# A change to a kernel

A Trainium2 kernel in raw Bass. Each change is traced through the code before it is run; then its result is given, and at the end why.

## The inputs

From the reference program:

~~~python
kernel_name = 'mk_decoder_postln_d1_seqx_r2_c735e5'
~~~

The reference program's inputs, by name, type and shape:

~~~text
x: float32 [16, 224, 512]
ctx_1024: float32 [16, 750, 512]
L0_attn_Wq: float32 [32, 32]
L0_attn_Wk: float32 [32, 32]
L0_attn_Wv: float32 [32, 32]
L0_attn_Wu: float32 [512, 512]
L0_attn_bu: float32 [512]
L0_xattn_Wq: float32 [512, 512]
L0_xattn_bq: float32 [512]
L0_xattn_Wk: float32 [512, 512]
L0_xattn_bk: float32 [512]
L0_xattn_Wv: float32 [512, 512]
L0_xattn_bv: float32 [512]
L0_ffn_wf: float32 [512, 512]
L0_ffn_uf: float32 [512, 512]
L0_ffn_bf: float32 [512]
L0_ffn_wi: float32 [512, 512]
L0_ffn_ui: float32 [512, 512]
L0_ffn_bi: float32 [512]
L0_ffn_wc: float32 [512, 512]
L0_ffn_uc: float32 [512, 512]
L0_ffn_bc: float32 [512]
L0_ffn_wo: float32 [512, 512]
L0_ffn_uo: float32 [512, 512]
L0_ffn_bo: float32 [512]
L0_ffn_in_c: float32 [512]
~~~

## The kernel

This version passes the check below. Parts that the changes do not touch are left out, as marked.

~~~python
from contextlib import ExitStack
from dataclasses import dataclass
import numpy as np
import concourse.bass as bass
from concourse import mybir
F32 = mybir.dt.float32
F32R = mybir.dt.float32r
BF16 = mybir.dt.bfloat16
U16 = mybir.dt.uint16
ALU = mybir.AluOpType
ACT = mybir.ActivationFunctionType
AX = mybir.AxisListType
B, T, D = 16, 224, 512
H, C = 16, 32
TC = 2
R = T // TC
KC = D // 128
# ... lines 18 to 20 left out
G = 4
# ... lines 22 to 24 left out
def wait(eng, sem, value):
    if not (isinstance(value, int) and value <= 0):
        eng.wait_ge(sem, value)
def within(n, end):
    return not isinstance(n, int) or 0 <= n < end
def load_weight(sp, buffer, landed, dram):
    sp.dma_start(buffer[:], dram.rearrange("(k p) e -> p k e", p=128)).then_inc(landed, 16)
def self_attention(nc, io, x1, raw, raw_in, shared, banks):
    with ExitStack() as ctx:
        def sb(name, shape, dt=F32):
            return ctx.enter_context(nc.sbuf_tensor("a_" + name, shape, dt))
        def sem(name):
            return ctx.enter_context(nc.semaphore("a_" + name))
        identity = shared.identity
        identity_b = sb("identity_b", [R, R], BF16)
        mask = sb("mask", [R, 2, R], BF16)
        wq4 = sb("wq4", [C, G, C])
        wk4 = sb("wk4", [C, G, C])
        a_diag = sb("a_diag", [128, 128])
        wv_diag = sb("wv_diag", [128, 128])
# ... lines 45 to 54 stand in the diff
        zs = sb("zs", [128, NG, T])
        nmax = sb("nmax", [R, 2, TC, G])
        rsum = sb("rsum", [R, 2, TC, G])
        rinv = sb("rinv", [R, 2, TC, G])
        p0, p1 = shared.p0, shared.p1
        pt0 = sb("pt0", [R, 2, G, T])
        pt1 = sb("pt1", [R, 2, G, R])
        yt_hi = sb("yt_hi", [128, 2, NG, T], F32R)
        yt_lo = sb("yt_lo", [128, 2, NG, T], F32R)
        r = sb("r", [R, TC, D])
        stats = sb("stats", [R, TC, 6])
        mv = sb("mv", [R, TC, 2])
        veps = sb("veps", [R, TC, 1])
        mhalf = shared.mhalf
        rstd = sb("rstd", [R, TC, 1])
        xn = sb("xn", [R, TC, D])
        ps_s, ps_t, ps_w, ps_z = banks[:, 0:G, :], banks[:, G:G + 2, :], banks[:, G + 2, :], banks[:, G + 3, :]
        bk_all = shared.bk_all
        ones = sb("ones", [128, R])
        bq = sb("bq", [128, KC, 1])
        bk = sb("bk", [128, KC, 1])
        const_ready = sem("const_ready")
        bias_in = sem("bias_in")
        spread = sem("spread")
        job_mm = sem("job_mm")
        job_round = sem("job_round")
        job_done = sem("job_done")
        wv_round = sem("wv_round")
        w_in = sem("w_in")
        wu_in = sem("wu_in")
        diag_in = sem("diag_in")
        bu_in = sem("bu_in")
# ... lines 87 to 93 stand in the diff
        z_done = sem("z_done")
        zc_done = sem("zc_done")
        s_done = sem("s_done")
        max_done = sem("max_done")
        exp_done = sem("exp_done")
        rinv_done = sem("rinv_done")
        norm_done = sem("norm_done")
        t_done = sem("t_done")
        ptd_done = sem("ptd_done")
        pta_done = sem("pta_done")
        pv_done = sem("pv_done")
        yh_done = sem("yh_done")
        yl_done = sem("yl_done")
        wu_done = sem("wu_done")
        r_done = shared.r_done
        stats_done = sem("stats_done")
        mv_done = sem("mv_done")
# ... lines 111 to 122 left out
        WU, KB, MP = 0, KC, KC + 1
        JOBS = MP + KC
        def sync(sp):
            def columns(b, odd):
# ... lines 127 to 129 left out
                sp.dma_start(xt[:, odd, :, :], io["xt"][b].rearrange("(g p) t -> p g t", p=128)).then_inc(xt_in[odd], 16)
            def rows(b, odd):
# ... lines 132 to 134 left out
                sp.dma_start(xrow[:, odd, :, :], io["x"][b].rearrange("(c p) d -> p c d", p=R)).then_inc(xrow_in[odd], 16)
            def residual_rows(b, odd):
                if not within(b, B):
                    return
                wait(sp, r_done, TC * (b - 1))
                sp.dma_start(xres[:, odd, :, :], io["x"][b].rearrange("(c p) d -> p c d", p=R)).then_inc(xres_in[odd], 16)
            def store(b):
                if not within(b, B):
                    return
                sp.wait_ge(xn_done, TC * (b + 1))
                sp.dma_start(x1[b].rearrange("(c p) d -> p c d", p=R), xn[:]).then_inc(stored, 16)
            def step(b, odd):
                columns(b + 1, 1 - odd)
                residual_rows(b - 1, 1 - odd)
                store(b - 3)
                rows(b + 1, 1 - odd)
            columns(0, 0)
            for j in range(G):
                sp.dma_start(wq4[:, j, :], io["wq"]).then_inc(w_in, 16)
                sp.dma_start(wk4[:, j, :], io["wk"]).then_inc(w_in, 16)
            load_weight(sp, wu_raw, wu_in, io["wu_t"])
# ... lines 156 to 164 stand in the diff
            rows(0, 0)
            load_weight(sp, raw[0], raw_in[0], io["xwq"])
            columns(1, 1)
            load_weight(sp, raw[1], raw_in[1], io["xwk"])
            rows(1, 1)
            load_weight(sp, raw[2], raw_in[2], io["xwv_t"])
            sp.dma_start(shared.bv_all[:], io["xbv"].rearrange("(a d) -> a d", a=1).to_broadcast((R, D))).then_inc(shared.bv_in, 16)
            for b in range(1, 4):
                step(b, b % 2)
            with sp.Fori(2, B // 2 - 1) as i:
                for odd in range(2):
                    step(2 * i + odd, odd)
            step(B - 2, B % 2)
            sp.dma_start(shared.ct_raw[:], io["ct"][0].rearrange("(k p) t -> p k t", p=128)).then_inc(shared.ct_in, 16)
            sp.dma_start(shared.cx_raw[:], io["cx"][0].rearrange("(c p) d -> p c d", p=XR)).then_inc(shared.cx_in, 16)
            sp.wait_ge(stored, 16 * (B - 5))
            sp.dma_start(shared.x1_raw[:], x1[0].rearrange("(c p) d -> p c d", p=R)).then_inc(shared.x1_in, 16)
            step(B - 1, (B - 1) % 2)
            step(B, B % 2)
            sp.wait_ge(s_done, G * STEPS)
            sp.wait_ge(stored, 16 * 2)
            sp.dma_start(shared.x1_odd[:], x1[1].rearrange("(c p) d -> p c d", p=R)).then_inc(shared.x1_odd_in, 16)
# ... lines 187 to 193 stand in the diff
                if not within(m, PAIRS):
                    return
                wait(pe, xt_in[odd], 16 * landed)
                wait(pe, yl_done, 2 * m - 4)
                wait(pe, zc_done, m)
                mm = pe.matmul(ps_z[:, 0:2 * T], a_diag[:], xt[:, odd, 2 * j:2 * j + 2, :], start=True, stop=True)
                if isinstance(m, int) and m in ZBIAS:
                    if m == ZBIAS[0]:
                        pe.wait_ge(bias_in, 32)
                        pe.wait_ge(raw_in[1], 16)
                        pe.wait_ge(spread, KC)
                        for k in range(KC):
                            pe.matmul(ps_z[0:R, QK:QK + 1], bk_all[:, k, :], bq[:, k, :], start=(k == 0), stop=(k == KC - 1))
                    for ck in ZBIAS_PART[m]:
                        for k in range(KC):
                            mm = pe.matmul(ps_z[:, ZB + ck:ZB + ck + 1], raw[1][:, k, 128 * ck:128 * ck + 128], bq[:, k, :],
                                           start=(k == 0), stop=(k == KC - 1))
                mm.then_inc(z_done, 1)
            def s(n, m, odd, g):
# ... lines 213 to 215 left out
                for h in range(G):
                    rows = slice(C * h, C * h + C)
                    wait(pe, exp_done, G * (n - 1) + h + 1)
                    pe.matmul(ps_s[0:R, h, 0:T], zs[rows, g, R:T], xt[rows, odd, g, :], start=True, stop=False, skip_group_check=True)
                for h in range(G):
                    rows = slice(C * h, C * h + C)
                    pe.matmul(ps_s[0:R, h, T:T + R], zs[rows, g, 0:R], xt[rows, odd, g, 0:R], start=False, stop=False,
                              skip_group_check=True)
                for h in range(G):
                    pe.matmul(ps_s[0:R, h, R:T + R], identity_b[:], mask[:, :, :], start=False, stop=True,
                              skip_group_check=True).then_inc(s_done, 1)
# ... lines 227 to 237 left out
                mm.then_inc(t_done, 1)
            def pv(n, g, odd, landed, m):
                if not within(n, STEPS):
                    return
                wait(pe, ptd_done, 2 * (n + 1))
                wait(pe, pta_done, n + 1)
                wait(pe, xrow_in[odd], 16 * landed)
                wait(pe, zc_done, min(m, PAIRS) if isinstance(m, int) else m)
                wait(pe, yl_done, n)
                for h in range(G):
                    pe.matmul(ps_z[C * h:C * h + C, 0:T], xrow[:, odd, 0, 128 * g + C * h:128 * g + C * h + C], pt0[:, g % 2, h, :],
                              start=True, stop=False, skip_group_check=True)
                for h in range(G):
                    mm = pe.matmul(ps_z[C * h:C * h + C, R:T], xrow[:, odd, 1, 128 * g + C * h:128 * g + C * h + C], pt1[:, g % 2, h, :],
                                   start=False, stop=True, skip_group_check=True)
                mm.then_inc(pv_done, 1)
            def wu(b, odd, c, first, last):
# ... lines 255 to 270 stand in the diff
                if piece == 0 and j > 0:
                    pe.wait_ge(job_done, j)
                if j < KB:
                    if j == 0:
                        pe.wait_ge(wu_in, 16)
                        pe.wait_ge(diag_in, 4 * 16)
                    pe.matmul(ps_w[:, :], wv_diag[:], wu_raw[:, j, :], start=True, stop=True).then_inc(job_mm, 1)
                    return
                if j == KB:
                    if piece == 0:
                        pe.wait_ge(raw_in[0], 16)
                        pe.wait_ge(spread, KC)
                    mm = pe.matmul(ps_w[0:R, :], bk_all[:, piece, :], raw[0][:, piece, :], start=(piece == 0), stop=(piece == KC - 1))
                else:
                    dk = j - MP
                    if dk == 0 and piece == 0:
                        pe.wait_ge(raw_in[1], 16)
                    mm = pe.matmul(ps_w[:, :], raw[0][:, piece, 128 * dk:128 * dk + 128], raw[1][:, piece, :],
# ... lines 289 to 314 left out
                        i += 1
                if ck == KC - 1:
                    mm.then_inc(shared.zt_done, 1)
            def late(n):
                if n == STEPS + 1:
                    first_turn()
                if n == STEPS + 3:
                    first_zt(0)
                    first_zt(1)
                if n == STEPS + 5:
                    first_zt(2)
                    first_zt(3)
            pe.wait_ge(prep_act, 1)
            z(0, 0, 0, 1)
            def steps(i, odd):
                b = 2 * i + odd
# ... lines 331 to 341 stand in the diff
                        late(n)
                    s(n, 2 * b + g // 2, odd, g)
                    w(0, 1)
                    pv(n - 3, (g - 3) % NG, *((odd, i + 1) if g == 3 else (1 - odd, i + odd)), 2 * b + (1, 2, 2, 3)[g])
                    w(1, 2)
                    t(n - 2, (g - 2) % NG, 1)
                    w(2, 3)
                    t(n - 2, (g - 2) % NG, 2)
                    w(3, 4)
                    if g == 0:
                        z(2 * b + 1, odd, 1, i + 1)
                    if g == 2:
                        z(2 * b + 2, 1 - odd, 0, i + odd + 1)
                    w(4, 5)
                    t(n - 1, (g - 1) % NG, 0)
                    w(5, 7)
            for b in range(4):
                steps(b // 2, b % 2)
            with pe.Fori(2, B // 2 - 1) as i:
                for odd in range(2):
                    steps(i, odd)
            for b in range(B - 2, B + 2):
# ... lines 364 to 370 stand in the diff
            a.then_inc(prep_act, 1)
            def exp(n, g, heads):
                if not within(n, STEPS):
                    return
                wait(act, t_done, 3 * (n - 3))
                for h in heads:
                    wait(act, max_done, G * n + h + 1)
                    for c in (1, 0):
                        src = ps_s[0:R, h, 0:T] if c else ps_s[0:R, h, T:T + R]
                        e = act.activation((p1 if c else p0)[:, g, h, :], src, ACT.Exp, bias=nmax[:, g % 2, c, h:h + 1],
                                           accum_out=rsum[:, g % 2, c, h:h + 1])
                    e.then_inc(exp_done, 1)
            def yh(n, g, b, odd):
                if not within(n, STEPS):
                    return
                if g == 0:
# ... lines 387 to 392 stand in the diff
                wait(act, pv_done, n - 1)
                wait(act, t_done, 3 * n + 3)
                act.activation(transposed(g, 2), unit_bank(g, 2), ACT.Copy).then_inc(pta_done, 1)
            def z_copy(m, j):
                if not within(m, PAIRS):
                    return
                wait(act, z_done, m + 1)
                wait(act, s_done, 2 * G * (m - 1))
                a = act.activation(zs[:, 2 * j:2 * j + 2, :], ps_z[:, 0:2 * T], ACT.Copy)
                if isinstance(m, int) and m in ZBIAS:
                    if m == ZBIAS[0]:
                        act.activation(shared.qk_bias[:], ps_z[0:R, QK:QK + 1], ACT.Copy)
                    ck = ZBIAS_PART[m][0]
# ... lines 406 to 414 stand in the diff
                act.activation(x_hi[:, 0:2, :], ps_s[:, 0, 0:2 * T].rearrange("p (k t) -> p k t", k=2), ACT.Copy)
                act.activation(x_hi[:, 2:4, :], ps_s[:, 1, 0:2 * T].rearrange("p (k t) -> p k t", k=2), ACT.Copy).then_inc(shared.x1th_done, 1)
                act.wait_ge(shared.ct_in, 16)
                act.wait_ge(t_done, 3 * STEPS)
                for k in range(KC):
                    act.activation(shared.ct_hi[:, k, 0:TX], shared.ct_raw[:, k, :], ACT.Copy).then_inc(shared.cth_done, 1)
            def first_z():
                z_hi, _ = shared.zt_first
                act.wait_ge(shared.zt_done, 1)
                for k in range(KC):
                    a = act.activation(z_hi[:, k, :], ps_s[:, 2 + k // 2, (k % 2) * T:(k % 2) * T + T], ACT.Identity,
                                       bias=shared.zbias[:, k:k + 1])
                a.then_inc(shared.zth_done, 1)
            def steps(b, odd):
# ... lines 429 to 434 stand in the diff
                    pt_copy(n - 2, (g - 2) % NG)
                    if isinstance(n, int) and n == STEPS + 1:
                        first_columns()
                    if g == 0:
                        z_copy(2 * b + 1, 1)
                    if g == 2:
                        z_copy(2 * b + 2, 0)
            for b in range(4):
                steps(b, b % 2)
            with act.Fori(2, B // 2 - 1) as i:
                for odd in range(2):
                    steps(2 * i + odd, odd)
            for b in range(B - 2, B + 1):
                steps(b, b % 2)
            first_z()
        def vector(dve):
            def smax(n, g):
                if not within(n, STEPS):
                    return
                for h in range(G):
                    wait(dve, s_done, G * n + h + 1)
                    dve.tensor_reduce(nmax[:, g % 2, 1, h:h + 1], ps_s[0:R, h, 0:T], AX.X, ALU.max, negate=True)
                    dve.tensor_reduce(nmax[:, g % 2, 0, h:h + 1], ps_s[0:R, h, T:T + R], AX.X, ALU.max, negate=True)\
                       .then_inc(max_done, 1)
            def inverse(n, g):
                if not within(n, STEPS):
                    return
                wait(dve, exp_done, G * (n + 1))
                wait(dve, norm_done, 2 * (n - 1))
                dve.reciprocal(rinv[:, g % 2, :, :], rsum[:, g % 2, :, :]).then_inc(rinv_done, 1)
            def pt_copy(n, g, unit):
                if not within(n, STEPS):
                    return
# ... lines 468 to 470 left out
            def yl(n, g, odd):
# ... lines 472 to 474 left out
                dve.tensor_tensor(yt_lo[:, odd, g, :], ps_z[:, 0:T], yt_hi[:, odd, g, :], ALU.subtract).then_inc(yl_done, 1)
            def residual(b, odd, c, landed):
# ... lines 477 to 481 left out
                dve.tensor_tensor(r[:, c, :], ps_w[0:R, :], xres[:, odd, c, :], ALU.add).then_inc(r_done, 1)
            def statistics(b):
                if not within(b, B):
                    return
                for c in range(TC):
                    wait(dve, r_done, TC * b + c + 1)
                    dve.bn_stats(stats[:, c, :], r[:, c, :]).then_inc(stats_done, 1)
                for c in range(TC):
                    dve.wait_ge(prep_act, 1)
                    wait(dve, stats_done, TC * b + c + 1)
                    dve.bn_aggr(mv[:, c, :], stats[:, c, :]).then_inc(mv_done, 1)
                wait(dve, mv_done, TC * (b + 1))
                dve.tensor_scalar(veps[:, :, 0], mv[:, :, 1], EPS, None, ALU.add).then_inc(veps_done, 1)
            def norm(b):
                if not within(b, B):
                    return
                wait(dve, rstd_done, b + 1)
                wait(dve, stored, 16 * b)
# ... lines 500 to 512 stand in the diff
                    dve.tensor_copy(shared.kbias[:], ps_w[0:R, :]).then_inc(job_done, 1)
                    return
                hi, lo = (w_hi[:, j, :], w_lo[:, j, :]) if j < KB else (shared.m_hi[:, j - MP, :], shared.m_lo[:, j - MP, :])
                dve.tensor_copy(hi, ps_w[:, :]).then_inc(job_round, 1)
                dve.wait_ge(job_round, j + 1 if j < KB else j)
                dve.tensor_tensor(lo, ps_w[:, :], hi, ALU.subtract).then_inc(job_done, 1)
            def early(n, middle):
                if middle and n in (0, 1):
                    job_out(WU + 2 * n)
                if not middle and n in (1, 2):
                    job_out(WU + 2 * n - 1)
                if not middle and 3 <= n <= 7:
                    job_out(KB + n - 3)
            def first_columns_low():
                x_hi, x_lo = shared.x1t_first
                dve.wait_ge(shared.x1th_done, 1)
                for k in (0, 2):
                    v = dve.tensor_tensor(x_lo[:, k:k + 2, :], ps_s[:, k // 2, 0:2 * T].rearrange("p (k t) -> p k t", k=2),
                                          x_hi[:, k:k + 2, :], ALU.subtract)
# ... lines 532 to 539 left out
            def first_z_low():
                z_hi, z_lo = shared.zt_first
                dve.wait_ge(shared.zth_done, 1)
                for k in range(KC):
                    v = dve.scalar_tensor_tensor(out=z_lo[:, k, :], in0=ps_s[:, 2 + k // 2, (k % 2) * T:(k % 2) * T + T],
                                                 scalar=shared.zbias[:, k:k + 1], in1=z_hi[:, k, :], op0=ALU.add, op1=ALU.subtract)
# ... lines 546 to 561 left out
                    smax(n, g)
                    yl(n - 3, (g - 3) % NG, y_odd)
                    if isinstance(n, int):
                        early(n, True)
                    pt_copy(n - 2, (g - 2) % NG, 1)
                    if g == 3:
                        statistics(b - 2)
                    if g == 0:
                        norm(b - 3)
                    pt_copy(n - 1, (g - 1) % NG, 0)
            for b in range(4):
                steps(b // 2, b % 2)
            with dve.Fori(2, B // 2 - 1) as i:
                for odd in range(2):
                    steps(i, odd)
            for b in range(B - 2, B + 2):
                steps(b // 2, b % 2)
# ... lines 579 to 603 stand in the diff
                    if k == 0:
                        pool.wait_ge(raw_in[2], 16)
                    pool.tensor_copy(shared.wv_hi[:, k, :], raw[2][:, k, :]).then_inc(wv_round, 1)
                    pool.wait_ge(wv_round, k + 1)
                    pool.tensor_tensor(shared.wv_lo[:, k, :], raw[2][:, k, :], shared.wv_hi[:, k, :], ALU.subtract)
            def normalise(n, g):
                if not within(n, STEPS):
                    return
                wait(pool, rinv_done, n + 1)
                for c, p, w in ((1, p1, T), (0, p0, R)):
                    inv = rinv[:, g % 2, c, :].rearrange("p (h a) -> p h a", a=1).to_broadcast((R, G, w))
                    pool.tensor_tensor(p[:, g, :, :], p[:, g, :, :], inv, ALU.mult).then_inc(norm_done, 1)
            def power(b):
                if not within(b, B):
                    return
                wait(pool, veps_done, b + 1)
                wait(pool, xn_done, TC * b)
# ... lines 621 to 632 left out
            def first_context_low():
# ... lines 634 to 636 left out
                for k in range(KC):
                    pool.wait_ge(shared.cth_done, k + 1)
                    pool.tensor_tensor(shared.ct_lo[:, k, 0:TX], shared.ct_raw[:, k, :], shared.ct_hi[:, k, 0:TX], ALU.subtract)\
# ... lines 640 to 648 left out
def cross_attention(nc, io, x1, x1_halves, x2, x2_halves, raw, raw_in, shared, opening, banks):
    with ExitStack() as ctx:
        def sb(name, shape, dt=F32):
            return ctx.enter_context(nc.sbuf_tensor("x_" + name, shape, dt))
        def sem(name):
            return ctx.enter_context(nc.semaphore("x_" + name))
# ... lines 655 to 719 left out
        r_done = opening.r_done
# ... lines 721 to 729 left out
        def sync(sp):
# ... lines 731 to 736 left out
            def loads(b, odd):
                wait(sp, ctl_done, KC * b)
                sp.dma_start(ct_raw[:], io["ct"][b].rearrange("(k p) t -> p k t", p=128)).then_inc(ct_in, 16)
# ... lines 740 to 750 left out
                sp.dma_start(cx_raw[:], io["cx"][b].rearrange("(c p) d -> p c d", p=XR)).then_inc(cx_in, 16)
# ... lines 752 to 765 left out
            for b in range(1, 4):
                loads(b, b % 2)
                if b == 2:
                    sp.wait_ge(s_done, TC)
                    for i, name in enumerate(("wf_t", "wi_t")):
                        load_weight(sp, raw[i], raw_in[i], io[name])
                    with nc.allow_non_contiguous_dma(reason="biases by partition"):
                        for j, n in enumerate("fic"):
                            sp.dma_start(opening.bias[:, j, :], io["b" + n].rearrange("(k p) -> p k", p=128)).then_inc(opening.b_in, 16)
                        sp.dma_start(opening.c0[:], io["in_c"].rearrange("(k p) -> p k", p=128)).then_inc(opening.b_in, 16)
# ... lines 776 to 782 left out
            load_weight(sp, raw[2], raw_in[2], io["wc_t"])
# ... lines 784 to 792 left out
        def tensor(pe):
# ... lines 794 to 810 left out
            def zt(b):
                wait(pe, x1tl_done, b + 1)
                wait(pe, r_done, TC * (b - 1))
                if isinstance(b, int) and b == 1:
                    pe.wait_ge(shared.r_done, TC * B)
# ... lines 816 to 904 left out
        def scalar(act):
            def x1th(b):
                if not (isinstance(b, int) and b == 1):
                    wait(act, x1t_in, 16 * (b - 1))
                    wait(act, zt_done, b)
                    act.activation(x1t_hi[:], x1t[:], ACT.Copy).then_inc(x1th_done, 1)
# ... lines 911 to 913 left out
                act.activation(x1t_hi[:, 0:2, :], ps_g[:, 0, 0:2 * T], ACT.Copy)
                act.activation(x1t_hi[:, 2:4, :], ps_g[:, 1, 0:2 * T], ACT.Copy).then_inc(x1th_done, 1)
            def cth(b):
                wait(act, ct_in, 16 * (b + 1))
                wait(act, s_done, TC * b)
                for k in range(KC):
                    act.activation(ct_hi[:, k, 0:TX], ct_raw[:, k, :], ACT.Copy).then_inc(cth_done, 1)
            def pth(b):
                wait(act, ot_done, 2 * b)
                for j in range(XC // 2):
                    wait(act, pt_done, XC // 2 * b + j + 1)
                    act.activation(pt_hi[:, 2 * j:2 * j + 2, :], ps_s[0:XR, j, 0:2 * T], ACT.Copy).then_inc(pth_done, 1)
# ... lines 926 to 931 left out
            def oth(b):
                wait(act, out_done, TC * b)
                for half in range(2):
                    wait(act, ot_done, 2 * b + half + 1)
                    act.activation(ot_hi[:, 2 * half:2 * half + 2, :], ps_g[:, half, 0:2 * T], ACT.Copy).then_inc(oth_done, 1)
            def cxh(b):
                wait(act, cx_in, 16 * (b + 1))
                wait(act, ot_done, 2 * b)
                for j in range(XC):
                    act.activation(cx_hi[:, j, :], cx_raw[:, j, :], ACT.Copy).then_inc(cxh_done, 1)
# ... lines 942 to 955 left out
            def separate_ahead(b):
                wait(act, ahead_in, 16 * (b - 1))
                wait(act, ahead_stored, 16 * (b - 2))
                act.activation(ahead_halves[:], ahead[:].bitcast(U16).rearrange("p c (d w) -> p c w d", w=2), ACT.Copy).then_inc(ahead_done, 1)
            def separate(b):
                wait(act, xn_done, TC * (b + 1))
                wait(act, halves_stored, 16 * b)
                act.activation(halves[:], xn[:].bitcast(U16).rearrange("p c (d w) -> p c w d", w=2), ACT.Copy).then_inc(halves_done, 1)
            def next_columns(b):
# ... lines 965 to 967 left out
                act.activation(opening.xt_hi[:, :, b, :], opening.x2t[b][:], ACT.Copy).then_inc(opening.xth_done, 1)
            def next_weight(i):
                act.wait_ge(raw_in[i], 16 * 2)
                act.wait_ge(s_done, TC * B)
                act.activation(opening.w[i][0][:], raw[i][:], ACT.Copy).then_inc(opening.act_rounded, 1)
# ... lines 973 to 1005 left out
        def vector(dve):
            def x1tl(b):
                wait(dve, x1th_done, b + 1)
                if not (isinstance(b, int) and b == 1):
                    dve.tensor_tensor(x1t_lo[:], x1t[:], x1t_hi[:], ALU.subtract).then_inc(x1tl_done, 1)
                    return
                dve.tensor_tensor(x1t_lo[:, 0:2, :], ps_g[:, 0, 0:2 * T], x1t_hi[:, 0:2, :], ALU.subtract)
                dve.tensor_tensor(x1t_lo[:, 2:4, :], ps_g[:, 1, 0:2 * T], x1t_hi[:, 2:4, :], ALU.subtract).then_inc(x1tl_done, 1)
# ... lines 1014 to 1021 left out
            def ptl(b):
                for j in range(XC // 2):
                    wait(dve, pth_done, XC // 2 * b + j + 1)
                    q = dve.tensor_tensor(pt_lo[:, 2 * j:2 * j + 2, :], ps_s[0:XR, j, 0:2 * T], pt_hi[:, 2 * j:2 * j + 2, :],
                                          ALU.subtract)
                q.then_inc(ptl_done, 1)
            def ztl(b):
                wait(dve, zth_done, b + 1)
                for k in range(KC):
                    q = dve.scalar_tensor_tensor(out=zt_lo[:, k, :], in0=pair(ps_h, k), scalar=zbias[:, k:k + 1],
                                                 in1=zt_hi[:, k, :], op0=ALU.add, op1=ALU.subtract)
                q.then_inc(ztl_done, 1)
            def otl(b):
                for half in range(2):
                    wait(dve, oth_done, 2 * b + half + 1)
                    q = dve.tensor_tensor(ot_lo[:, 2 * half:2 * half + 2, :], ps_g[:, half, 0:2 * T], ot_hi[:, 2 * half:2 * half + 2, :], ALU.subtract)
# ... lines 1038 to 1043 left out
            def residual(b, odd, rows=range(TC)):
                wait(dve, x1b_done, b + 1)
                for c in rows:
                    wait(dve, out_done, TC * b + c + 1)
                    dve.scalar_tensor_tensor(out=r[:, c, :], in0=ps_h[0:R, c, :], scalar=rinv[:, c:c + 1], in1=x1b[:, odd, c, :],
                                             op0=ALU.mult, op1=ALU.add).then_inc(r_done, 1)
            def statistics(b):
                for c in range(TC):
                    wait(dve, r_done, TC * b + c + 1)
# ... lines 1053 to 1059 left out
            def inverse(b):
                wait(dve, exp_done, TC * (b + 1))
                wait(dve, r_done, TC * b)
                dve.reciprocal(rinv[:], rsum[:]).then_inc(rinv_done, 1)
            def norm(b):
# ... lines 1065 to 1067 left out
                for c in range(TC):
                    dve.tensor_scalar(xn[:, c, :], r[:, c, :], mv[:, c, 0:1], rstd[:, c, :], ALU.subtract, ALU.mult)\
                       .then_inc(xn_done, 1)
            def next_columns_low(b):
                dve.wait_ge(opening.xth_done, b + 1)
                dve.tensor_tensor(opening.xt_lo[:, :, b, :], opening.x2t[b][:], opening.xt_hi[:, :, b, :], ALU.subtract)\
                   .then_inc(opening.xtl_done, 1)
            def next_weight_low(i):
                dve.wait_ge(opening.act_rounded, 1)
                dve.tensor_tensor(opening.w[i][1][:], raw[i][:], opening.w[i][0][:], ALU.subtract).then_inc(opening.w_split[i], 1)
# ... lines 1078 to 1120 left out
        def gpsimd(pool):
            pool.wait_ge(shared.xn_done, TC * B)
            pool.wait_ge(shared.bv_in, 16)
            def residual_bias(i, odd):
                b = 2 * i + odd
                wait(pool, x1_in[odd], 16 * (i + 1))
                wait(pool, r_done, TC * (b - 1))
                pool.tensor_tensor(x1b[:, odd, :, :], x1_raw[odd][:], bv_all[:, :].rearrange("p (a d) -> p a d", a=1).to_broadcast((R, TC, D)),
                                   ALU.add).then_inc(x1b_done, 1)
            def ctl(b):
                for k in range(KC):
                    wait(pool, cth_done, KC * b + k + 1)
                    pool.tensor_tensor(ct_lo[:, k, 0:TX], ct_raw[:, k, :], ct_hi[:, k, 0:TX], ALU.subtract).then_inc(ctl_done, 1)
            def cxl(b):
                for j in range(XC):
                    wait(pool, cxh_done, XC * b + j + 1)
                    pool.tensor_tensor(cx_lo[:, j, :], cx_raw[:, j, :], cx_hi[:, j, :], ALU.subtract).then_inc(cxl_done, 1)
# ... lines 1138 to 1141 left out
            def next_weight(i):
# ... lines 1143 to 1147 left out
                pool.tensor_tensor(lo[:], raw[i][:], hi[:], ALU.subtract).then_inc(opening.w_split[i], 1)
# ... lines 1149 to 1169 left out
def recurrence(nc, io, x2_halves, identity, cc, raw, raw_in, opening, closing, banks):
    GATES = ("f", "i", "c")
    HC = KC // 2
    TILES = 3 * KC
    with ExitStack() as ctx:
        def sb(name, shape, dt=F32):
            return ctx.enter_context(nc.sbuf_tensor("f_" + name, shape, dt))
        def sem(name):
            return ctx.enter_context(nc.semaphore("f_" + name))
# ... lines 1179 to 1181 left out
        plan = [(io[n + "_t"], *w[n]) for n in ("wf", "wi", "wc", "uf", "ui", "uc")] + [(io["wo_t"], *wf), (io["uo_t"], *wi)]
# ... lines 1183 to 1237 left out
        def gpsimd(pool):
# ... lines 1239 to 1241 left out
            def split(i):
# ... lines 1243 to 1246 left out
                pool.tensor_tensor(lo[:], raw[i % 3][:], hi[:], ALU.subtract).then_inc(w_split[i], 1)
# ... lines 1248 to 1250 left out
        def tensor(pe):
            def x_part(pair, half):
# ... lines 1253 to 1255 left out
                for j, n in enumerate(GATES):
                    for k2 in range(HC):
                        t = 6 * half + 2 * j + k2
                        m = slice(128 * (HC * half + k2), 128 * (HC * half + k2) + 128)
# ... lines 1260 to 1277 left out
            def c_tile(half, j, k2, ks):
                m = slice(128 * (HC * half + k2), 128 * (HC * half + k2) + 128)
                hi, lo = w["u" + GATES[j]]
                for k in ks:
                    pe.matmul(ps_gate[:, 2 * j + k2, 0:2 * T], hi[:, k, m], cc[:, k, :, :], start=(k == 0), stop=False, skip_group_check=True)
                for k in ks:
                    mm = pe.matmul(ps_gate[:, 2 * j + k2, 0:T], lo[:, k, m], cc[:, k, 0, :], start=False, stop=(k == KC - 1),
                                   skip_group_check=True)
# ... lines 1286 to 1296 left out
            def pair_steps(i):
                first, second = 2 * i, 2 * i + 1
                if not (isinstance(i, int) and i == 0):
                    wait(pe, cl_done, 2 * first)
                    c_gate(first, 0, 0)
                    c_gate(first, 0, 1)
                    c_gate(first, 0, 2)
                    if isinstance(i, int) and i == B // 2 - 1:
                        closing.turn(pe, 0)
                    for j in range(3):
                        c_gate(first, 1, j)
# ... lines 1308 to 1327 left out
            pe.wait_ge(opening.r_done, TC * B)
# ... lines 1329 to 1335 left out
        def scalar(act):
            def xth(b, a):
# ... lines 1338 to 1341 left out
                act.activation(xt_hi[:, :, a, :], x2t[:, a, :, :], ACT.Copy).then_inc(xth_done, 1)
# ... lines 1343 to 1356 left out
            def gate_tanh(b, half, j):
                cols = slice(HC * half, HC * half + HC)
                wait(act, add_done, 6 * (b - 1) + 3 * half + j + 1)
                act.activation(gate[:, j, cols, :], gate[:, j, cols, :], ACT.Tanh, scale=0.5 if j < 2 else 1.0).then_inc(act_done, 1)
            def opening_gates():
                act.wait_ge(u_done, 1)
                for j in range(3):
                    act.activation(u_bias[:, j, :], ps_gate[:, U_BANK, KC * j:KC * j + KC], ACT.Copy, scale=0.5 if j < 2 else 1.0)\
# ... lines 1365 to 1402 left out
            def last_weight(k):
                act.wait_ge(raw_in[7 % 3], 16 * 4)
                act.wait_ge(xpart_done, TILES * (B // 2) - 2)
                act.activation(plan[7][1][:, k, :], raw[7 % 3][:, k, :], ACT.Copy).then_inc(act_rounded, 1)
            def round_weight(i):
                act.wait_ge(raw_in[i % 3], 16 * (i // 3 + 2))
                act.activation(plan[i][1][:], raw[i % 3][:], ACT.Copy).then_inc(act_rounded, 1)
# ... lines 1410 to 1426 left out
        def vector(dve):
# ... lines 1428 to 1433 left out
            def xtl(b, a):
# ... lines 1435 to 1437 left out
                dve.tensor_tensor(xt_lo[:, :, a, :], x2t[:, a, :, :], xt_hi[:, :, a, :], ALU.subtract).then_inc(xtl_done, 1)
            def add(b, odd_pair, a, half, j):
                cols = slice(HC * half, HC * half + HC)
# ... lines 1441 to 1448 left out
            def cell(b, half):
                n = 2 * b + half
                cols = slice(HC * half, HC * half + HC)
# ... lines 1452 to 1461 left out
            def split(b, half):
                n = 2 * b + half
                cols = slice(HC * half, HC * half + HC)
# ... lines 1465 to 1468 left out
                dve.scalar_tensor_tensor(out=cc[:, cols, 1, :], in0=state[:, cols, :], scalar=0.5, in1=cc[:, cols, 0, :],
                                         op0=ALU.mult, op1=ALU.subtract).then_inc(cl_done, 1)
# ... lines 1471 to 1483 left out
            def last_weight_low(k):
                dve.wait_ge(act_rounded, 4 + k)
                dve.tensor_tensor(plan[7][2][:, k, :], raw[7 % 3][:, k, :], plan[7][1][:, k, :], ALU.subtract).then_inc(w_split[7], 1)
# ... lines 1487 to 1512 left out
            def split_weight(i):
                dve.wait_ge(act_rounded, ROUNDED[i])
                dve.tensor_tensor(plan[i][2][:], raw[i % 3][:], plan[i][1][:], ALU.subtract).then_inc(w_split[i], 1)
# ... lines 1516 to 1526 left out
def output_gate(nc, io, x2, out, identity, cc, banks, wo, uo, closing):
    P = 128
    TILES = B * T // P
# ... lines 1530 to 1534 left out
    with ExitStack() as ctx:
        def sb(name, shape, dt=F32):
            return ctx.enter_context(nc.sbuf_tensor("o_" + name, shape, dt))
        def sem(name):
            return ctx.enter_context(nc.semaphore("o_" + name))
        bo_all = closing.bo_all
        mhalf = closing.mhalf
        base = sb("base", [R, TC, D])
# ... lines 1543 to 1570 left out
        r_done = sem("r_done")
# ... lines 1572 to 1587 left out
        def sync(sp):
            def load(n):
                if n >= SLOTS:
                    sp.wait_ge(r_done, n - SLOTS + 1)
# ... lines 1592 to 1595 left out
            sp.dma_start(bo_all[:], io["bo"].rearrange("(a d) -> a d", a=1).to_broadcast((R, D))).then_inc(bo_in, 16)
# ... lines 1597 to 1603 left out
            for j in range(TURNS):
                for p, q, t, n in pieces(j):
                    sp.dma_start(turned[p:p + n, j, :], base[t:t + n, q, :]).then_inc(turned_in[j // 2], 16)
# ... lines 1607 to 1644 left out
        def xth(act, n):
# ... lines 1646 to 1650 left out
            act.activation(xt_hi[:, n % 2, :, :], turn_bank(n), ACT.Copy).then_inc(xth_done, 1)
        def xtl(dve, n):
# ... lines 1653 to 1655 left out
            dve.tensor_tensor(xt_lo[:, n % 2, :, :], turn_bank(n), xt_hi[:, n % 2, :, :], ALU.subtract).then_inc(xtl_done, 1)
# ... lines 1657 to 1675 left out
        def scalar(act):
            def tanh(n):
                act.wait_ge(pre_done, n + 1)
                if n >= 4:
                    act.wait_ge(r_done, n - 3)
# ... lines 1681 to 1687 left out
        def vector(dve):
# ... lines 1689 to 1696 left out
            def statistics(n):
# ... lines 1698 to 1700 left out
                dve.wait_ge(r_done, n + 1)
# ... lines 1702 to 1706 left out
            def norm(n):
# ... lines 1708 to 1713 left out
                dve.tensor_scalar(y[:, n % 4, :], r[:, s, :], mv[:, s, 0:1], rstd[:, s, :], ALU.subtract, ALU.mult).then_inc(y_done, 1)
# ... lines 1715 to 1717 left out
            dve.tensor_tensor(base[:], ps_b[0:R, :, :], bo_all[:, :].rearrange("p (a d) -> p a d", a=1).to_broadcast((R, TC, D)),
# ... lines 1719 to 1730 left out
            last = TILES - 1
            dve.tensor_tensor(r[:, last % 4, :], h[:, last % 4, :], x2_rows_of(last), ALU.add).then_inc(r_done, 1)
            statistics(last)
            norm(TILES - 2)
            norm(last)
        def gpsimd(pool):
            pool.wait_ge(closing.add_done, STATE_ADDS)
            def residual(n):
# ... lines 1739 to 1743 left out
                pool.tensor_tensor(r[:, n % 4, :], h[:, n % 4, :], x2_rows_of(n), ALU.add).then_inc(r_done, 1)
# ... lines 1745 to 1756 left out
class Shared:
# ... lines 1758 to 1802 left out
    r_done: object
    xn_done: object
@dataclass
class Opening:
# ... lines 1807 to 1819 left out
    r_done: object
# ... lines 1821 to 1849 left out
def decoder(nc, io, out):
    x1 = nc.dram_tensor("x1_scratch", (B, T, D), F32, kind="Internal").ap()
# ... lines 1852 to 1854 left out
    with ExitStack() as ctx:
        def sb(name, shape, dt=F32):
            return ctx.enter_context(nc.sbuf_tensor(name, shape, dt))
        def sem(name):
            return ctx.enter_context(nc.semaphore(name))
# ... lines 1860 to 1875 left out
        x1t_first, zt_first = (tuple(at(f"first{i}{part}", raw_at[i] - arena_at + part * 4 * KC * T, [128, KC, T]) for part in range(2))
# ... lines 1877 to 1879 left out
        opening = Opening(
# ... lines 1881 to 1883 left out
            r_done=sem("x_r_done"), xn_done=sem("x_xn_done"),
# ... lines 1885 to 1889 left out
        banks = ctx.enter_context(nc.psum_tensor("banks", [128, 8, 512], F32))
        with ExitStack() as ctx2:
# ... lines 1892 to 1898 left out
            shared = Shared(
# ... lines 1900 to 1909 left out
                **{n: sem("x1_" + n) for n in ("x1t_done", "x1th_done", "x1tl_done", "zt_done", "zth_done", "ztl_done", "cth_done",
                                               "ctl_done", "dot_done", "rowbias_done", "x1_odd_in", "r_done", "xn_done")})
            first = self_attention(nc, io, x1, raw, raw_in, shared, banks)
            second = cross_attention(nc, io, x1, x1_halves, x2, x2_halves, raw, raw_in, shared, opening, banks)
# ... lines 1914 to 1919 left out
        third = recurrence(nc, io, x2_halves, identity, cc, raw, raw_in, opening, closing, banks)
        fourth = output_gate(nc, io, x2, out, identity, cc, banks, opening.w[0], opening.w[1], closing)
        block = ctx.enter_context(nc.Block())
        @block.sync
        def _(sp):
            first.sync(sp)
# ... lines 1926 to 1929 left out
        def _(pe):
            first.tensor(pe)
# ... lines 1932 to 1935 left out
        def _(act):
            first.scalar(act)
# ... lines 1938 to 1941 left out
        def _(dve):
            first.vector(dve)
# ... lines 1944 to 1947 left out
        def _(pool):
            first.gpsimd(pool)
# ... lines 1950 to 1952 left out
def kernel(**inputs):
# ... lines 1954 to 1956 left out
    laid_out = {
# ... lines 1958 to 1965 left out
        "bu": a["L0_attn_bu"],
# ... lines 1967 to 1979 left out
    arrays, io = {}, {}
    for name, array in laid_out.items():
        arrays["in_" + name] = np.ascontiguousarray(array)
        io[name] = nc.dram_tensor("in_" + name, array.shape, F32, kind="ExternalInput").ap()
    out = nc.dram_tensor("out", (B, T, D), F32, kind="ExternalOutput").ap()
    decoder(nc, io, out)
    result = run_bass_kernel_spmd(nc, [arrays], core_ids=[0])
    return result.results[0]["out"]
~~~

## The check

Each version is built for the chip and then run in the instruction-level simulator with its race detector on. The run must end, and the outputs must be finite and agree with the reference within bounds. A version can fail by a data race, a semaphore race, a deadlock, NaN or inf, wrong values, a read of memory that it has not written, or a refusal by the build. The simulator fills memory that was never written with NaN and refuses most reads of bytes that still belong to an earlier tile. The race detector takes semaphore waits and drains, with what follows from them, as order. Queue order serves between TensorE's matmuls and transposes, except in the row-tile case below; on another engine it does not order a compute instruction's write after an earlier compute instruction's read, whatever the distance. It also counts as data races, when nothing orders them, two engines on one PSUM bank and 32-partition quadrant, reads included; two matmuls from different row tiles of one tiling mode into one bank and quadrant; and two Pool instructions in which different Q7 cores both read or both write the same 16 partitions, the cores being counted from each operand's start partition. A wait on an engine's compute instruction covers its earlier compute instructions. Most reads of SBUF or PSUM bytes last written under another tensor's name are refused, padding included.

## Change 1, to the kernel above

~~~diff
--- before.py
+++ after.py
@@ -45,10 +45,7 @@
         wu_raw = shared.wu_raw
         w_hi = sb("w_hi", [128, KC, D], F32R)
         w_lo = sb("w_lo", [128, KC, D], F32R)
-        bu_raw = sb("bu_raw", [128, D])
-        bu_split = sb("bu_split", [128, D], F32R)
-        two_rows = sb("two_rows", [128, R])
-        two_rows_r = sb("two_rows_r", [128, R], F32R)
+        bu_all = sb("bu_all", [R, D])
         xt = sb("xt", [128, 2, NG, T])
         xrow = sb("xrow", [R, 2, TC, D])
         xres = sb("xres", [R, 2, TC, D])
@@ -87,7 +84,7 @@
         prep_id = sem("prep_id")
         prep_mm = sem("prep_mm")
         prep_act = sem("prep_act")
-        prep_dve = sem("prep_dve")
+        opened = sem("opened")
         xt_in = [sem(f"xt_in{i}") for i in range(2)]
         xrow_in = [sem(f"xrow_in{i}") for i in range(2)]
         xres_in = [sem(f"xres_in{i}") for i in range(2)]
@@ -156,9 +153,7 @@
             sp.wait_ge(const_ready, 1)
             for g in range(G):
                 sp.dma_start(wv_diag[C * g:C * g + C, C * g:C * g + C], io["wv"]).then_inc(diag_in, 16)
-            sp.wait_ge(const_ready, 2)
-            for row in (0, 32):
-                sp.dma_start(bu_raw[row:row + 1, :], io["bu"].rearrange("(a d) -> a d", a=1)).then_inc(bu_in, 16)
+            sp.dma_start(bu_all[:], io["bu"].rearrange("(a d) -> a d", a=1).to_broadcast((R, D))).then_inc(bu_in, 16)
             with nc.allow_non_contiguous_dma(reason="biases by partition"):
                 sp.dma_start(bq[:], io["xbq"].rearrange("(k p a) -> p k a", p=128, a=1)).then_inc(bias_in, 16)
                 sp.dma_start(bk[:], io["xbk"].rearrange("(k p a) -> p k a", p=128, a=1)).then_inc(bias_in, 16)
@@ -187,7 +182,7 @@
             for b in range(B + 1, B + 3):
                 step(b, b % 2)
         def tensor(pe):
-            pe.wait_ge(const_ready, 8)
+            pe.wait_ge(const_ready, 6)
             pe.wait_ge(w_in, 2 * G * 16)
             pe.matmul(ps_z[:, 0:128], wq4[:, :, :], wk4[:, :, :], start=True, stop=True).then_inc(prep_mm, 1)
             def z(m, odd, j, landed):
@@ -255,16 +250,14 @@
                 if not within(b, B):
                     return
                 if first == 0:
-                    if isinstance(b, int) and b == 0 and c == 0:
-                        pe.wait_ge(job_done, JOBS)
-                        pe.wait_ge(prep_dve, 1)
                     wait(pe, yl_done, NG * (b + 1))
-                    wait(pe, r_done, TC * b + c)
-                products = [(two_rows_r[:], bu_split[:])]
+                    wait(pe, opened, TC * b + c + 1)
+                products = []
                 for y, w in ((yt_hi, w_hi), (yt_hi, w_lo), (yt_lo, w_hi)):
                     products += [(y[:, odd, k, c * R:c * R + R], w[:, k, :]) for k in range(KC)]
                 for i in range(first, last):
-                    mm = pe.matmul(ps_w[0:R, :], *products[i], start=(i == 0), stop=(i == len(products) - 1))
+                    mm = pe.matmul(ps_w[0:R, :], *products[i], start=False, stop=(i == len(products) - 1),
+                                   skip_group_check=True)
                 if last == len(products):
                     mm.then_inc(wu_done, 1)
             def job(j, piece):
@@ -331,11 +324,11 @@
                 for g in range(NG):
                     n = NG * b + g
                     projection = {3: (b - 1, 1 - odd, 0), 0: (b - 2, odd, 0), 1: (b - 2, odd, 1), 2: (b - 2, odd, 1)}[g]
-                    base = 7 if g % 2 == 0 else 0
+                    base, low = (6, 6) if g % 2 == 0 else (-1, 0)
                     def w(first, last):
                         if isinstance(n, int) and n < 2 * NG:
                             early(n, first)
-                        first, last = (min(base + i, 1 + 3 * KC) for i in (first, last))
+                        first, last = (min(max(base + i, low), low + 6) for i in (first, last))
                         if first < last:
                             wu(*projection, first, last)
                     if isinstance(n, int):
@@ -364,7 +357,7 @@
                 steps(b // 2, b % 2)
         def scalar(act):
             act.wait_ge(prep_mm, 1)
-            act.wait_ge(const_ready, 8)
+            act.wait_ge(const_ready, 6)
             for g in range(G):
                 own = slice(C * g, C * g + C)
                 a = act.activation(a_diag[own, own], ps_z[own, C * g:C * g + C], ACT.Copy, scale=float(D) ** -0.5)
@@ -387,6 +380,13 @@
                     wait(act, wu_done, TC * (b - 1))
                 wait(act, pv_done, n + 1)
                 act.activation(yt_hi[:, odd, g, :], ps_z[:, 0:T], ACT.Copy).then_inc(yh_done, 1)
+            def open_projection(b, c):
+                if not within(b, B):
+                    return
+                if isinstance(b, int) and b == 0 and c == 0:
+                    act.wait_ge(job_done, JOBS)
+                wait(act, r_done, TC * b + c)
+                act.activation(ps_w[0:R, :], bu_all[:], ACT.Copy).then_inc(opened, 1)
             def pt_copy(n, g):
                 if not within(n, STEPS):
                     return
@@ -406,9 +406,7 @@
                     a = act.activation(shared.zbias[:, ck:ck + 2], ps_z[:, ZB + ck:ZB + ck + 2], ACT.Copy)
                 a.then_inc(zc_done, 1)
             z_copy(0, 0)
-            act.activation(two_rows_r[:], two_rows[:], ACT.Copy).then_inc(prep_act, 1)
-            act.wait_ge(bu_in, 32)
-            act.activation(bu_split[:], bu_raw[:], ACT.Copy).then_inc(prep_act, 1)
+            act.wait_ge(bu_in, 16)
             def first_columns():
                 x_hi, _ = shared.x1t_first
                 act.wait_ge(shared.x1t_done, 1)
@@ -429,6 +427,8 @@
                 for g in range(NG):
                     n = NG * b + g
                     y_odd = odd if g == 3 else 1 - odd
+                    if g % 2 == 1:
+                        open_projection(*((b - 1, 0) if g == 3 else (b - 2, 1)))
                     exp(n, g, (0,))
                     yh(n - 3, (g - 3) % NG, b, y_odd)
                     exp(n, g, (1, 2, 3))
@@ -500,13 +500,10 @@
                 for c in range(TC):
                     dve.tensor_scalar(xn[:, c, :], r[:, c, :], mv[:, c, 0:1], rstd[:, c, :], ALU.subtract, ALU.mult)\
                        .then_inc(xn_done, 1)
-            dve.wait_ge(const_ready, 9)
+            dve.wait_ge(const_ready, 7)
             dve.wait_ge(bias_in, 32)
             for k in range(KC):
                 dve.tensor_scalar(bk_all[:, k, :], ones[:], bk[:, k, :], None, ALU.mult).then_inc(spread, 1)
-            dve.wait_ge(prep_act, 3)
-            low = slice(32, 33)
-            dve.tensor_tensor(bu_split[low, :], bu_raw[low, :], bu_split[low, :], ALU.subtract).then_inc(prep_dve, 1)
             def job_out(j):
                 dve.wait_ge(job_mm, j + 1)
                 if j == KB:
@@ -579,25 +576,19 @@
             norm(B - 1)
         def gpsimd(pool):
             pool.memset(wv_diag[:], 0.0).then_inc(const_ready, 1)
-            pool.memset(bu_raw[:], 0.0).then_inc(const_ready, 1)
             pool.memset(a_diag[:], 0.0).then_inc(const_ready, 1)
-            pool.memset(two_rows[:], 0.0).then_inc(const_ready, 1)
             pool.memset(identity[:], 1.0).then_inc(const_ready, 1)
             pool.memset(mask[:], 0.0).then_inc(const_ready, 1)
             pool.memset(mhalf[:], -0.5).then_inc(const_ready, 1)
-            pool.wait_ge(const_ready, 7)
+            pool.wait_ge(const_ready, 5)
             pool.affine_select(out=identity[:], in_=identity[:], compare_op=ALU.is_equal, fill=0.0, base=0,
                                pattern=[[-1, 128]], channel_multiplier=1).then_inc(prep_id, 1)
             pool.affine_select(out=mask[:], in_=mask[:], compare_op=ALU.is_ge, fill=NEG, base=0,
                                pattern=[[0, 2], [-1, R]], channel_multiplier=1).then_inc(prep_id, 1)
             pool.wait_ge(prep_id, 2)
-            pool.memset(two_rows[0:1, :], 1.0).then_inc(prep_id, 1)
-            pool.wait_ge(prep_id, 3)
-            pool.memset(two_rows[32:33, :], 1.0).then_inc(prep_id, 1)
-            pool.wait_ge(prep_id, 4)
             pool.tensor_copy(identity_b[:], identity[0:R, 0:R]).then_inc(const_ready, 1)
             pool.memset(ones[:], 1.0).then_inc(const_ready, 1)
-            pool.wait_ge(const_ready, 9)
+            pool.wait_ge(const_ready, 7)
             def early(n):
                 if 4 <= n < 4 + KC:
                     k = n - 4
~~~

### Trace

1. Hunks in order.
 - Buffers: `bu_raw`, `bu_split`, `two_rows`, `two_rows_r` go; `bu_all` [R, D] F32 arrives.
 - Semaphores: `prep_dve` goes, `opened` arrives.
 - SP: one broadcast DMA fills `bu_all`, `bu_in` += 16; the `const_ready` 2 wait goes.
 - PE: `const_ready` 8 becomes 6.
 - `wu`: waits on `job_done`, `prep_dve`, `r_done` go, `opened` comes; 12 products, all `start=False`, into `ps_w` (bank 6).
 - PE piece windows: `base, low`.
 - ACT: `const_ready` 6; new `open_projection`, called at odd g; rounding of the bias rows goes; `bu_in` wait is 16.
 - DVE: `const_ready` 9 becomes 7; the low-part subtraction goes.
 - Pool: three zero or row memset groups go; waits become 5 and 7.

2. Pool constants. The increments now are `wv_diag` 1, `a_diag` 2, `identity` 3, `mask` 4, `mhalf` 5. `pool.wait_ge(const_ready, 5)` matches. Two selects bring `prep_id` to 2, and the wait is 2. `identity_b` gives 6 and `ones` gives 7. PE and ACT wait for 6, which covers `identity_b` and `a_diag`; DVE reads `ones` after 7; SP needs `wv_diag`, the first increment. All four agree.

3. Bias load. `bu_all` is [112, 512] F32, filled by one DMA with a +16. Its first reader is ACT, after `act.wait_ge(bu_in, 16)`. The DMA waits on nothing from ACT on the printed SP lines. `prep_act` now stops at 1, and the remaining printed waits on it (`pe` and `statistics`) ask for 1. Closed.

4. Does `start=False` really add to the bias? The Trainium skill's PSUM page says ScalarE writes neither set nor clear the written bits, and a matmul without `first_mm` adds only where the bit is set. The seed is not zero, so the bits must be set. The last jobs write `ps_w[:, :]` with full 512 columns and 128 partitions, `start=(piece == 0)`, then further pieces. After them every bit of bank 6 is set in all four quadrants. `wu` no longer uses `start=True`, and the printed writers of other banks (`ps_s` 0 to 3, `ps_z` 7) clear only their own bank. The bits therefore stay set in what is printed. ACT writes F32 into PSUM, a 4-byte dtype, which is legal.

5. Ordering on bank 6. The first open waits `job_done >= 9` (JOBS = 5 + 4), so DVE has finished reading jobs. Later opens wait `r_done >= 2b + c`, the residual read of the preceding tile. PE then waits `opened >= 2b + c + 1`. The reads of `w_hi` and `w_lo` on PE follow `job_done` through the same ACT wait. No two engines are unordered there.

6. Piece windows. For odd g, base -1 and low 0: the calls (0,1),(1,2),(2,3),(3,4),(4,5),(5,7) become (0,0),(0,1),(1,2),(2,3),(3,4),(4,6). For even g, base 6 and low 6: (6,7),(7,8),(8,9),(9,10),(10,11),(11,12). Together these are products 0 to 11, and `last == len(products)` at 12 gives one `wu_done`. `first == 0` occurs once, at an odd g. `early(n, first)` still sees the unmodified indices. The windows are right.

7. Can the ACT wait at the front of a step block the pipeline in the middle? Take b = 5, g = 3, n = 23: `open_projection(4, 0)` waits `r_done >= 8`, which includes residual (3, 1). Its `wu` ends in PE step 22. PE step 22 needs `pta_done` for step 19 and `zc_done` 12, from ACT steps 21 and 20. DVE's `statistics(3)` in step 23 waits on the same `r_done`, so DVE must have issued that residual before it, and the printed calls from `smax` onward hold none, so it lies before `smax(23)`. For g = 1, n = 21, `open_projection(3, 1)` waits `r_done >= 7`. In the passing code PE made that wait in `w(0, 1)`, ahead of `pv(18)`, while DVE's `yl(18)` needs that `pv`; residual (3, 0) must then precede `yl`, hence `smax`. ACT is not in a cycle here.

8. First trip: n = 7 (b = 1, g = 3) opens (0, 0) after nine jobs. `early` on DVE handles job 8 at n = 7 in the not-middle call, which is not among the printed calls from `smax` onward. By the same argument as step 7 it precedes `yl(4)`. Then n = 9 (b = 2, g = 1) opens (0, 1). PE consumes them at the same n: 7 waits for 1, 9 waits for 2.

9. Last trips: do both engines run equally far? PE ends with `for b in range(B - 2, B + 2)`, that is b = 14, 15, 16, 17. ACT ends with `for b in range(B - 2, B + 1)`, that is b = 14, 15, 16, then `first_z()`. The ACT loop suited `yh(n - 3)`, whose last n is 66 in b = 16.

10. Count of `opened`. ACT at g = 3 calls `(b - 1, 0)`: b = 1 to 16 gives tiles (0,0) to (15,0), 16 increments. At g = 1 it calls `(b - 2, 1)`: b = 2 to 16 gives (0,1) to (14,1), 15 increments. Tile (15, 1) would need b = 17, which ACT never runs. The Fori spans i = 2 to 6, b = 4 to 13, so no other trip supplies it. The total is 31.

11. PE at b = 17, g = 1 has projection `(b - 2, odd, 1)` = (15, 1, 1), which passes `within(15, 16)`. With `first == 0` it runs `wait(pe, opened, TC * b + c + 1)` = 32. The only increment of `opened` is in `open_projection`; the semaphore is local to `self_attention`, and the ACT code between the loops and `def vector` is fully printed. The value stops at 31. PE never gets past this wait; `wu_done` stays at 31, residual (15, 1) never comes, `r_done` never reaches 32, and `pe.wait_ge(shared.r_done, TC * B)` in cross attention is also out of reach.

12. Weighing: the bits, the bank order, the constants and the windows hold on the printed lines. One fault is certain on every schedule: the final projection half is never opened because ACT's loop is one batch short. The forecast is a hang with PE waiting for `opened` 32 while it stands at 31.

Verdict before the run: it deadlocks (chance of passing: 3 in 100).

### Result

The version deadlocked.

~~~text
DeadlockException: Deadlock detected!
simulate(): machine quiescent with 29 timeline(s) still parked — deadlock:
  core 0 I-11451: parked on SemWait { wait: SyncWait { sync_type: semaphore, id: 183, ant_name: Some("a_veps_done"), wait_mode: sem_ge_imm, wait_value: Some(16), wait_reg: None }, receive_overhead_ns: 8 }
  core 0 I-219: parked on SemWait { wait: SyncWait { sync_type: semaphore, id: 145, ant_name: Some("x1_xn_done"), wait_mode: sem_ge_imm, wait_value: Some(32), wait_reg: None }, receive_overhead_ns: 0 }
  core 0 I-2762: parked on SemWait { wait: SyncWait { sync_type: semaphore, id: 160, ant_name: Some("a_opened"), wait_mode: sem_ge_imm, wait_value: Some(32), wait_reg: None }, receive_overhead_ns: 29 }
  core 0 I-7433: parked on SemWait { wait: SyncWait { sync_type: semaphore, id: 145, ant_name: Some("x1_xn_done"), wait_mode: sem_ge_imm, wait_value: Some(32), wait_reg: None }, receive_overhead_ns: 4 }
  core 0 I-9584: parked on SemWait { wait: Sync
~~~

## Trying a fix

Steps 9 to 11 found this fault: `a_opened` stops at 31 because ACT ends at b = 16, while PE (I-2762) needs 32 for tile (15, 1). The `x1_xn_done` waits for 32 are downstream; the message is cut after I-9584.

~~~diff
--- before.py
+++ after.py
@@ -448,4 +448,5 @@
                 steps(b, b % 2)
             first_z()
+            open_projection(B - 1, 1)
         def vector(dve):
             def smax(n, g):
~~~

The added call supplies increment 32 once `r_done` reaches 31. It stands after `first_z()`, whose `zt_done` comes from `late(69)`, ahead of PE's wait for `opened` 32, so neither holds the other; a DVE wait on `zth_done` is served first too. The added risk is small. What remains is a fault that the hang hid: left-out matmuls that clear the written bits of bank 6, or a race near the end. Chance of passing: 85 in 100.

The patched version passed the check.

The pass confirms that tile (15, 1) lacked only its opening, and that no second fault lay behind the hang in the simulator; the patched version was not run on a chip. The patch cures the fault: it writes the missing bias and supplies the missing increment, with every wait kept. It gives up no part of the change. Running ACT's last loop to `B + 2` would also issue the call, but was not run. The places of DVE's residual and `zth_done` calls are in left-out lines, so it is the pass, not the printed code, that shows `r_done` reaching 31 for the added call.

## Why change 1 failed

The deciding rule comes from the code: a wait for a count needs that many increments, and `open_projection` is the only source of `opened`. Before the change PE opened each tile itself, with `start=(i == 0)` on the bias product, inside its own loop to `B + 2`, so ACT's shorter loop did no harm. A chip would be harmed too: the Trainium skill's page on debugging hangs names an unsatisfiable set of semaphore waits as a usual cause of kernel hangs.

The trace in hindsight. The forecast was right, and by the true cause. Steps 9 to 11 decided it. The message shows the unmet wait for 32 but not the value of `a_opened`; the count of 31 comes from the loops, and the pass with one more increment bears it out. Steps 7 and 8 placed DVE's residual and job calls by inference, since those calls are left out. The patched version's pass supports them, and it also supports steps 4 and 6 on the accumulate bits and the piece windows, in the simulator only. Step 4 rested on the printed writers of bank 6.

To carry over. When a per-tile handshake moves to another engine in a software pipeline, count the producer's increments over that engine's own loop bounds, last trip included, against the consumer's highest wait.
